# A change to a kernel

A Trainium2 kernel in raw Bass. Each change is traced through the code before it is run; then its result is given, and at the end why.

## The inputs

The reference program's inputs, by name, type and shape:

~~~text
x: float32 [64, 64, 1024]
cond_512: float32 [64, 128]
L0_cond_weights: float32 [4, 64, 64, 3]
L0_cond_biases: float32 [4, 64]
L0_cond_mod_w: float32 [4, 64, 128]
L0_cond_mod_b: float32 [4, 64]
L1_cond_weights: float32 [4, 64, 64, 3]
L1_cond_biases: float32 [4, 64]
L1_cond_mod_w: float32 [4, 64, 128]
L1_cond_mod_b: float32 [4, 64]
L2_cond_weights: float32 [4, 64, 64, 3]
L2_cond_biases: float32 [4, 64]
L2_cond_mod_w: float32 [4, 64, 128]
L2_cond_mod_b: float32 [4, 64]
L3_cond_weights: float32 [4, 64, 64, 3]
L3_cond_biases: float32 [4, 64]
L3_cond_mod_w: float32 [4, 64, 128]
L3_cond_mod_b: float32 [4, 64]
~~~

## The kernel

This version passes the check below. Parts that the changes do not touch are left out, as marked.

~~~python
from contextlib import ExitStack
import numpy as np
import concourse.bass as bass
from concourse import mybir
F32 = mybir.dt.float32
F32R = mybir.dt.float32r
ALU = mybir.AluOpType
ACT = mybir.ActivationFunctionType
IDENT = ACT.Identity
NB, C, L, SD = 64, 64, 1024, 128
NBLK, NLAY, K = 4, 4, 3
NL = NBLK * NLAY
SCALE = 1.0 / float(np.sqrt(C * K ** 2))
EPS = 1e-8
M = L // 2
# ... lines 16 to 20 left out
QS = 4
# ... lines 22 to 24 left out
NQ = NN // QS
V_LEAD, G_LEAD = 7, 4
V_LATE, G_LATE = {0: -3, 2: 1}, {1: 0}
NW = 2
# ... lines 29 to 31 left out
PARTS = (slice(2, 3), slice(0, 2), slice(3, 4))
NPART = len(PARTS)
BUILD = {36: 0, 40: 1}
BUILD_FIRST = {12: 0, 16: 1}
# ... lines 36 to 43 left out
WALL = OFF_W0 + 4 * C
NY, NO, NS_ = 8, 3, 8
YT, OT, ST = 0, NY * C, (NY + NO) * C
NSET = NS_ * C
HEAD = NB + 2 * NL + C
SMALL = HEAD + 7 * K + (8 + 3) * K
LT = {2: 0, 0: 1, 3: 2}
NJ = 7
RJ = slice(1, 6)
ALLBLUR = [1, 6, 15, 20, 15, 6, 1]
ZP, OP, VG, EP = 0, 2, 4, 6
LEFT, RIGHT = 0, 1
Z_L, Z_R2, Z_R1 = 0, 1, 2
Y_IN, Y_R2, Y_R1, Y_OUT, Y_RX = 0, 1, 2, 3, 4
P_R2, P_R1, P_L, Q_R2, Q_R1, Q_L, B_L, B_R = range(8)
S_R2, S_R1, S_OUT, S_L, S_R = range(5)
ENDS = ((0, 1), (M - 2, M - 1), (M - 1, M))
def blur_table():
    t = np.zeros((2 * C, NJ * K), np.float32)
    for half in range(2):
        for j in range(NJ):
# ... lines 65 to 84 left out
def build(nc, x, ends, pack, taps, w3in, small, sets, out):
    ctx = ExitStack()
    with ctx:
        def sb(name, shape, dt=F32):
            return ctx.enter_context(nc.sbuf_tensor(name, shape, dt))
        def sem(name):
            return ctx.enter_context(nc.semaphore(name))
        ps = ctx.enter_context(nc.psum_tensor("ps", [128, 8, 512], F32))
        pk = sb("pk", [128, NBLK, WALL])
        w3f = sb("w3f", [128, NBLK, 2, C])
        misc = sb("misc", [128, SMALL])
        beta = sb("beta", [128, NB])[:, :]
        w0h = sb("w0h", [128, NW, 4, C], F32R)
        w0l = sb("w0l", [128, NW, 4, C], F32R)
        w2h = sb("w2h", [128, NW, 4, C], F32R)
        w2l = sb("w2l", [128, NW, 4, C], F32R)
        w2d = sb("w2d", [128, NW, 4, C], F32R)
        rh = sb("rh", [128, NW, NJ, C], F32R)
        rl = sb("rl", [128, NW, NJ, C], F32R)
        w2dl = sb("w2dl", [128, NW, 4, C], F32R)
        rd = sb("rd", [128, NW, NJ, C], F32R)
        rdl = sb("rdl", [128, NW, NJ, C], F32R)
        names = ["S0", "T1", "bz", "bx", "E1", "E2", "D3", "ub", "sbb", "c3"]
        tab = {n: sb(f"t_{n}", [128, NBLK, NB]) for n in names}
        Bk = sb("Bk", [128, NBLK + 1, NB])
        X = sb("X", [128, NR * GS, XW])
        xh = [sb(f"xh{i}", [128, XW + 1], F32R) for i in range(3)]
        xl = [sb(f"xl{i}", [128, XW + 1], F32R) for i in range(3)]
        zh = [sb(f"zh{i}", [128, M + 4], F32R) for i in range(2)]
        zl = [sb(f"zl{i}", [128, M + 4], F32R) for i in range(2)]
        w3q = sb("w3q", [128, 2, QS, C])
# ... lines 116 to 123 stand in the diff
        xr = sb("xr", [128, 6, NB])
        xe = sb("xe", [128, 6, NB])
        ze = sb("ze", [128, 3, NB])
        yq = sb("yq", [128, 5, NB])
        ye = sb("ye", [128, 8, NB])
        se = sb("se", [128, 5, NB])
# ... lines 130 to 133 left out
        LC = NLAY * C
        scr = sb("scr", [128, LC * (K + 6) + 2 * NJ * C + 8 * C])
# ... lines 136 to 142 left out
        rf = [xcols(LC * (K + 6) + i * NJ * C, NJ * C).rearrange("p (j c) -> p j c", j=NJ) for i in range(2)]
        etmp = xcols(LC * (K + 6) + 2 * NJ * C, 8 * C).rearrange("p (j c) -> p j c", j=8)
# ... lines 145 to 159 left out
        s = {n: sem(f"s_{n}") for n in [
            "c_small", "w3in",
            "w2hi", "w0hi", "wl", "w2l", "w0l", "rp", "rf", "rhi", "rl", "rt", "rdd", "S0", "wsq", "w1t", "w2f", "wa2", "wa", "coef", "w0f", "wb", "w3rest",
            "ws", "wts", "Sp", "sq", "Dp", "var", "rcp", "var0", "sqrt", "e2", "warm",
            "Sp2", "sall", "wsq2", "sq2", "Dp2", "Dp01",
            "bv1", "bp1", "bv2", "bp2", "tabs",
# ... lines 166 to 172 stand in the diff
        s_pack = [sem(f"s_pack{k}") for k in range(NBLK)]
        s_taps = [sem(f"s_taps{k}") for k in range(NBLK)]
        s_sets = [sem(f"s_sets{k}") for k in range(NBLK)]
        NP = NR * GS // 2
        s_in = [sem(f"s_in{i}") for i in range(NP)]
        s_out = [sem(f"s_out{i}") for i in range(NP)]
# ... lines 179 to 186 left out
        def v_at(n):
            if n in V_LATE or n in V_LATE.values():
                return (V_LATE[n] + V_LEAD) // QS if n in V_LATE else None
            q, i = divmod(n + V_LEAD, QS)
            return q if i == 0 and 0 <= q < NQ else None
        def g_at(n):
            if n in G_LATE or n in G_LATE.values():
                return (G_LATE[n] + G_LEAD) // QS if n in G_LATE else None
            q, i = divmod(n + G_LEAD, QS)
# ... lines 196 to 207 left out
        def finished_at(n):
            first = (NBLK - 1) * NB
            start = first + EDGE_SLOT + EDGE_STEPS[-1] + 1
            done, at = [], first
            for i in range(start, n + 1):
                done = list(range(at, min(at + 4, i - 1, NN)))
                at += len(done)
# ... lines 215 to 230 left out
        def build_at(n):
            k, i = n // NB, n % NB
            at = [(0, BUILD_FIRST[n])] if n in BUILD_FIRST else []
            return at + ([(k + 1, BUILD[i])] if i in BUILD and k + 1 < NBLK else [])
# ... lines 235 to 241 left out
        def _(sp):
            def load(n):
                p, use = pair_of(n)
                st, k, b, sl = where(n)
                if use > 1:
                    sp.wait_ge(s_out[p], 32 * (use - 1))
                    if where(n - NR * GS)[1] < NBLK - 1:
                        sp.wait_ge(s["xr"], st - NR + 1)
                if k >= 1:
                    q, made = pair_of(n - NB)
                    sp.wait_ge(s_out[q], 32 * made)
                src = out if k else x
                sp.dma_start(X[:, sl:sl + 2, :], src[b:b + 2].rearrange("b p m -> p b m")).then_inc(s_in[p], 16)
            def store(n):
                p, use = pair_of(n)
                st, k, b, sl = where(n)
                if k < NBLK - 1:
                    sp.wait_ge(s["xnew"], n + 1)
                else:
                    sp.wait_ge(s["oed"], b + 1)
                if n == NN - 1:
                    sp.wait_ge(s["xlast"], 1)
                    sp.dma_start(out[b, :, 0:M // 2], X[:, sl, 0:M // 2]).then_inc(s["olast"], 16)
                    sp.wait_ge(s["xlast"], 2)
                    sp.dma_start(out[b, :, M // 2:XW], X[:, sl, M // 2:XW]).then_inc(s_out[p], 16)
                else:
                    sp.dma_start(out[b], X[:, sl, :]).then_inc(s_out[p], 16)
            sp.dma_start(misc[:, 0:HEAD], small[:, 0:HEAD]).then_inc(s["c_small"], 16)
            sp.dma_start(misc[:, HEAD:SMALL], small[:, HEAD:SMALL]).then_inc(s["coef"], 16)
            sp.dma_start(pk[:, 0, OFF_W2:OFF_WT], pack[0, :, OFF_W2:OFF_WT]).then_inc(s["w2f"], 16)
            sp.dma_start(pk[0:C, 0, OFF_WT + K * C:OFF_W1N], taps[0, 0:C, K * C:OFF_W1N - OFF_WT]).then_inc(s["wa"], 16)
            sp.dma_start(w3f[:, 0, :, :].rearrange("p j c -> p (j c)"), w3in[:, 0:2 * C]).then_inc(s["w3in"], 16)
            sp.dma_start(pk[:, 0, OFF_W0:WALL], taps[0, :, OFF_W0 - PACK:]).then_inc(s["w0f"], 16)
            load(0)
            load(2)
            sp.wait_ge(s["rhi"], 1)
            for h in range(2):
                sp.dma_start(rd[h * C:(h + 1) * C, 0, RJ].bitcast(F32), rh[0:C, 0, RJ].bitcast(F32)).then_inc(s["rdd"], 16)
# ... lines 280 to 285 stand in the diff
            for n in range(6, 2 * GS, 2):
                load(n)
            sp.dma_start(w3f[:, 1:, :, :].rearrange("p k j c -> p (k j c)"), w3in[:, 2 * C:]).then_inc(s["w3rest"], 16)
            for n in range(2 * GS, NR * GS, 2):
                load(n)
            for k in range(1, NBLK):
                sp.dma_start(pk[:, k, 0:PACK], pack[k]).then_inc(s_pack[k], 16)
                sp.dma_start(pk[:, k, PACK:WALL], taps[k]).then_inc(s_taps[k], 16)
                if k == 1:
                    sp.dma_start(xe[:, :, :], ends).then_inc(s["xend"], 16)
            for n in range(NN + 4):
                if n < NN and sets_at(n) is not None:
                    k = sets_at(n)
                    sp.wait_ge(s["eto"], k + 1)
                    sp.dma_start(pk[:, k, ST:ST + NSET], sets[k]).then_inc(s_sets[k], 16)
# ... lines 301 to 306 left out
            for n in range(NN - NR * GS, NN, 2):
                p, use = pair_of(n)
                sp.wait_ge(s_out[p], 32 * use)
            sp.wait_ge(s["olast"], 16)
        @block.tensor
        def _(pe):
            fl = ps[:, EP:EP + 2, :].rearrange("p k n -> p (k n)")
            def twice(at, n, a, b, first=True, last=True):
                for h in range(2):
                    m = pe.matmul(fl[h * C:(h + 1) * C, at:at + n], a, b, start=first, stop=last, skip_group_check=True)
# ... lines 317 to 372 left out
            def add(out_ap, a, b, first=False, last=False):
                return pe.matmul(out_ap, a, b, start=first, stop=last, skip_group_check=True)
            def conv0(n):
# ... lines 376 to 380 left out
                for d in range(2):
                    add(o, ah[:, 2 * d:2 * d + 2, :], h[:, d:d + M], first=(d == 0))
# ... lines 383 to 390 left out
            def convg(n):
                q, i, b = n // QS, n % QS, n % 2
                o, h, l = ps[:, OP + b, :], gh[n // 2 % 3][:, b], gl[n // 2 % 3][:, b]
                taps_at = [(2 * j, slice(ZPAD + d, ZPAD + d + M)) for j, d in enumerate((1, 0, -1, -2))]
                if n == NN - 1:
                    pe.wait_ge(s["zlo"], n + 1)
                    pe.wait_ge(s["xnew"], n - 1)
                    for part, name in ((0, "cglast"), (M // 2, "convg")):
                        for j, d in enumerate((1, 0, -1, -2)):
                            c, to = slice(ZPAD + d + part, ZPAD + d + part + M // 2), ps[:, EP if part else OP + b, part:part + M // 2]
                            add(to, h[:, 2 * j:2 * j + 2, :], zh[b][:, c], first=(j == 0))
# ... lines 402 to 406 left out
                if n == 0:
                    pe.wait_ge(s["ghs0"], 2)
                elif i % 2 == 0 or n == 1:
                    pe.wait_ge(s["ghs"], 2 * q + 1 + i // 2)
                if n >= 2:
                    pe.wait_ge(s["xnew"], n - 1)
                for j, c in taps_at:
                    add(o, h[:, j:j + 2, :], zh[b][:, c], first=(j == 0))
                    add(o, h[:, j:j + 2, :], zl[b][:, c])
                if n == 0:
                    pe.wait_ge(s["gl0"], 1)
                elif i % 2 == 0 or n == 1:
                    pe.wait_ge(s["gl"], 2 * q + 1 + i // 2)
# ... lines 420 to 422 left out
            def v_products(q):
                k = STEPS[q * QS // GS][1]
                wh, wl, wd, wdl = w2h[:, k % NW], w2l[:, k % NW], w2d[:, k % NW], w2dl[:, k % NW]
                a = ps[:, VG, :].rearrange("p (o s c) -> p o s c", o=2, s=QS)
                b = ps[:, VG + 1, 0:QS * C].rearrange("p (s c) -> p s c", s=QS)
                left, right = slice(0, 2), slice(2, 4)
                pe.wait_ge(s["w2l"], k + 1)
                if q >= 1:
                    pe.wait_ge(s["gp"], q)
                pe.wait_ge(s["w3h"], q + 1)
                add(a[:, 0], wh[:, left, :], w3h[:, 0], first=True)
                add(a[:, 0], wl[:, left, :], w3h[:, 0])
                add(a[:, 1], wh[:, right, :], w3h[:, 0])
                add(a[:, 1], wl[:, right, :], w3h[:, 0])
                pe.wait_ge(s["w3l"], q + 1)
                add(a[:, 0], wh[:, left, :], w3l[:, :, :])
                add(a[:, 1], wh[:, right, :], w3l[:, :, :])
                pe.wait_ge(s["wl"], k + 1)
                add(a[:, 1], wd[:, left, :], w3h[:, 1])
# ... lines 442 to 480 stand in the diff
                def at(bank, slot, n=1, rows=slice(0, 128)):
                    return ps[rows, bank, slot * NB:(slot + n) * NB]
                top, low = slice(0, C), slice(C, 128)
                if stage == 0:
                    pe.wait_ge(s["xg"], k + 1)
                    pe.wait_ge(s["bv2"], k + 1)
                    for d in range(2):
                        m = mm(at(EP, 0, 3), w0f[:, k, 2 * d:2 * d + 2, :], xe[:, 3 * d:3 * d + 3, :], d == 0, d == 1)
                    m.then_inc(s["zE"], 1)
                elif stage == 1:
# ... lines 491 to 494 left out
                    for to, slot, of, first, last in ((Y_R2, 2, Z_R1, True, False), (Y_R2, 6, Z_R2, False, True),
                                                      (Y_R1, 4, Z_R1, True, True), (Y_OUT, 0, Z_L, True, True)):
                        mm(at(EP + 1, to, 1, top), yt[:, k, slot, :], ze[:, of, :], first, last)
                        mm(at(EP + 1, to, 1, low), yt[:, k, slot + 1, :], ze[:, of, :], first, last)
                    mm(at(EP + 1, Y_RX, 1, top), yt[:, k, 6, :], ze[:, Z_R1, :], True, True)
                    mm(at(EP + 1, Y_RX, 1, low), yt[:, k, 1, :], ze[:, Z_R1, :], True, False)
                    mm(at(EP + 1, Y_IN, 1, top), yt[:, k, 2, :], ze[:, Z_L, :], True, True)
                    mm(at(EP + 1, Y_RX, 1, low), yt[:, k, 5, :], ze[:, Z_R2, :], False, True).then_inc(s["yE"], 1)
                elif stage == 2:
# ... lines 504 to 508 left out
                    mm(at(EP, S_R2, 3), st_[:, k, 0:2, :], ye[:, P_R2:P_L + 1, :], True, False)
                    mm(at(EP, S_R2, 3), st_[:, k, 2:4, :], ye[:, Q_R2:Q_L + 1, :], False, True)
                    mm(at(EP, S_L), st_[:, k, 4:6, :], ye[:, B_L, :], True, True)
                    mm(at(EP, S_R), st_[:, k, 6:8, :], ye[:, B_R, :], True, True).then_inc(s["sE"], 1)
                else:
                    pe.wait_ge(s["se"], k + 1)
                    pe.wait_ge(s["eto"], k + 1)
                    mm(at(EP + 1, LEFT, 1, top), ot[:, k, 0, :], se[:, S_L, :], True, True)
                    mm(at(EP + 1, LEFT, 1, low), ot[:, k, 0, :], se[:, S_OUT, :], True, False)
                    mm(at(EP + 1, RIGHT, 1, top), ot[:, k, 0, :], se[:, S_R2, :], True, False)
                    mm(at(EP + 1, LEFT, 1, low), ot[:, k, 1, :], se[:, S_L, :], False, True)
                    mm(at(EP + 1, RIGHT, 1, top), ot[:, k, 1, :], se[:, S_R1, :], False, True)
                    mm(at(EP + 1, RIGHT, 1, low), ot[:, k, 2, :], se[:, S_R, :], True, True).then_inc(s["oE"], 1)
# ... lines 522 to 525 left out
            pe.wait_ge(s["z0"], 1)
            for n in range(NN):
# ... lines 528 to 536 left out
                if g_at(n) is not None and n not in G_LATE:
                    g_products(g_at(n))
                k, stage = edge_at(n)
                if k is not None and stage < 3:
# ... lines 541 to 545 left out
                if k is not None and stage == 3:
# ... lines 547 to 551 left out
                if v_at(n) is not None:
                    v_products(v_at(n))
        @block.scalar
        def _(act):
# ... lines 556 to 561 left out
            def w2hi(k):
                if k >= NW:
                    act.wait_ge(s["V"], (k - NW + 1) * NB // QS)
                act.activation(w2h[:, k % NW], w2f[:, k], ACT.Copy)
                for h in range(2):
                    ins = act.activation(w2d[h * C:(h + 1) * C, k % NW], w2f[0:C, k], ACT.Copy)
                ins.then_inc(s["w2hi"], 1)
            def w0hi(k):
                if k >= NW:
                    act.wait_ge(s["conv0"], (k - NW + 1) * NB)
                act.activation(w0h[:, k % NW], w0f[:, k], ACT.Copy).then_inc(s["w0hi"], 1)
            def rhi(k):
                act.wait_ge(s["rf"], k + 1)
                if k >= NW:
# ... lines 576 to 581 stand in the diff
            def w2lows():
                act.wait_ge(s["w2l"], 1)
                for h in range(2):
                    ins = act.activation(w2dl[h * C:(h + 1) * C, 0], w2l[0:C, 0].bitcast(F32), ACT.Copy)
                ins.then_inc(s["wl"], 1)
            def root(l, count):
                act.wait_ge(s["rcp"], count)
                act.activation(dall[:, l, :], tmp[:, l, :], ACT.Sqrt).then_inc(s["sqrt"], 1)
            def setup(k, stage):
# ... lines 591 to 597 left out
                elif stage == RECIP:
                    root(slice(0, NLAY), k + NPART)
# ... lines 600 to 602 left out
            def xhi(n):
# ... lines 604 to 612 left out
                act.activation(xh[n % 3][:, 0:XW], X[:, sl, :], ACT.Copy, scale=tab["S0"][:, k, b:b + 1]) \
                    .then_inc(s["xhi"], 1)
            def zhi(n):
# ... lines 616 to 623 left out
                act.activation(zh[n % 2][:, ZPAD:ZPAD + M], ps[:, ZP + n % 2, :], IDENT,
                               bias=tab["bx"][:, k, b:b + 1]).then_inc(s["zhi"], 1)
# ... lines 626 to 630 left out
            def w3hi(q):
                act.wait_ge(s["w3q"], q + 1)
                if q >= 1:
                    act.wait_ge(s["V"], q)
                act.activation(w3h[:, :, :, :], w3q[:, :, :, :], ACT.Copy).then_inc(s["w3h"], 1)
            def vhi(q):
                act.wait_ge(s["vf"], q + 1)
# ... lines 638 to 644 stand in the diff
                    act.wait_ge(s["convg"], 2 * (h - 2))
                src, dst = gp[:, 2 * (h % 2):2 * (h % 2) + 2, :, :], gh[h % 3]
                act.activation(dst[:, :, 0:8:2, :], src, ACT.Copy).then_inc(s["gh"], 1)
                act.activation(dst[C:128, :, 1:8:2, :], src[0:C], ACT.Copy)
                act.activation(dst[0:C, :, 1:6:2, :], src[C:128, :, 1:4, :], ACT.Copy).then_inc(s["ghs"], 1)
            def ghi_first(i):
                act.wait_ge(s["gp0"], i + 1)
                src, dst, of = gp[:, i], gh[0][:, i], "" if i else "0"
                act.activation(dst[:, 0:8:2, :], src, ACT.Copy).then_inc(s["gh" + of], 1)
                odd = act.activation(dst[C:128, 1:8:2, :], src[0:C], ACT.Copy)
                if i:
                    odd = act.activation(dst[0:C, 1:6:2, :], src[C:128, 1:4, :], ACT.Copy)
                odd.then_inc(s["ghs" + of], 1)
# ... lines 658 to 663 left out
            act.activation(ssq[:, 2, :], ps[0:C, EP, 2 * NB:3 * NB], ACT.Square, bias=vec[0:C, 2:3]).then_inc(s["sq2"], 1)
# ... lines 665 to 669 left out
            act.activation(w2h[:, 0], w2f[:, 0], ACT.Copy).then_inc(s["w2hi"], 1)
# ... lines 671 to 674 left out
            act.activation(tab["S0"][:, 0, :], sall[:, 0, :], ACT.Copy).then_inc(s["S0"], 1)
            for h in range(2):
                act.activation(w2d[h * C:(h + 1) * C, 0], w2f[0:C, 0], ACT.Copy)
# ... lines 678 to 681 left out
            for layers in (PARTS[1], PARTS[2]):
                act.activation(var[:, layers, :], ps[:, EP + 1, layers.start * NB:layers.stop * NB]
                               .rearrange("p (l b) -> p l b", b=NB), IDENT, bias=eps[:, 0:1], scale=SCALE * SCALE) \
                    .then_inc(s["var0"], 1)
            act.wait_ge(s["w0f"], 16)
            w0hi(0)
            rhi(0).then_inc(s["rhi"], 1)
            xhi(0)
# ... lines 690 to 696 stand in the diff
            zhi(1)
            ghi_first(1)
            ghi(1)
# ... lines 700 to 709 stand in the diff
                    zhi(n + 1)
                for half in range(2):
                    if n - 1 - half >= 0 and g_at(n - 1 - half) is not None:
                        ghi(2 * g_at(n - 1 - half) + half)
                if v_at(n - 1) is not None:
                    vhi(v_at(n - 1))
                k, stages = setup_at(n)
                for stage in stages:
                    setup(k, stage)
                if v_at(n + 1) is not None:
                    w3hi(v_at(n + 1))
                if where(n)[1] == NBLK - 1:
# ... lines 722 to 728 stand in the diff
                dve.wait_ge(s["dve_set"], chain[0])
            def bc(a, n):
                return a.unsqueeze(2).broadcast_to([a.shape[0], a.shape[1], n])
            fl = ps[:, EP:EP + 2, :].rearrange("p k n -> p (k n)")
            def recip(l, count):
                if count > NPART:
                    dve.wait_ge(s["var"], count - NPART)
                dve.reciprocal(tmp[:, l, :], var[:, l, :]).then_inc(s["rcp"], 1)
            def styles(k):
                dve.tensor_copy(tab["S0"][:, k, :], sall[:, 0, :]).then_inc(s["S0"], 1)
            def newton(l, count):
                dve.wait_ge(s["sqrt"], count)
                a, b, c = tmp[:, l, :], dall[:, l, :], var[:, l, :]
                link(dve.scalar_tensor_tensor(a, b, -0.5 * SCALE, b, ALU.mult, ALU.mult))
                link(dve.tensor_tensor(a, a, c, ALU.mult))
                link(dve.scalar_tensor_tensor(b, a, 1.5 * SCALE, b, ALU.add, ALU.mult))
            def setup(k, stage):
                T = {n: t[:, k, :] for n, t in tab.items()}
                mb, bi = vec[:, 4 * k:4 * k + 4], [vec[:, NL + 4 * k + l:NL + 4 * k + l + 1] for l in range(NLAY)]
                def ch(a):
                    return a.broadcast_to([128, NB])
                if stage == SQUARES:
                    dve.wait_ge(s["wsq"], k + 1)
                    link(dve.tensor_tensor(wsum, wsq[:, :, 0, :], wsq[:, :, 1, :], ALU.add))
                    dve.tensor_tensor(wsum, wsum, wsq[:, :, 2, :], ALU.add).then_inc(s["ws"], 1)
                elif stage == STYLE:
                    dve.wait_ge(s["Sp"], k + 1)
                    link(dve.tensor_tensor(sall, fl[:, 0:4 * NB].rearrange("p (l b) -> p l b", l=NLAY), bc(mb, NB), ALU.add))
# ... lines 757 to 762 left out
                elif stage == RECIP:
                    recip(slice(0, NLAY), k + NPART)
                elif stage == NEWTON:
                    newton(slice(0, NLAY), k + NPART)
                    dve.tensor_tensor(T["E2"], sall[:, 3, :], dall[:, 2, :], ALU.mult).then_inc(s["e2"], 1)
                elif stage == TABLES:
                    link(dve.scalar_tensor_tensor(tmp[:, 0, :], var[:, 0, :], 1.0 / (SCALE * SCALE), dall[:, 0, :],
                                                  ALU.mult, ALU.mult))
                    dve.tensor_tensor(T["T1"], dall[:, 0, :], dall[:, 1, :], ALU.mult)
                    dve.tensor_tensor(T["E1"], sall[:, 2, :], sall[:, 1, :], ALU.mult)
                    link(dve.tensor_tensor(T["bz"], tmp[:, 0, :], ch(bi[0]), ALU.mult))
                    dve.tensor_copy(T["D3"], dall[:, 3, :])
                    link(dve.scalar_tensor_tensor(T["ub"], sall[:, 2, :], 2.0, ch(bi[1]), ALU.mult, ALU.mult))
# ... lines 776 to 778 left out
                elif stage in (R_TAP0, R_TAP1, R_TAP2):
                    t = stage - R_TAP0
                    w = w1T[:, k, t, :].unsqueeze(1).broadcast_to([128, 5, C])
                    link(dve.tensor_tensor(rf[min(t, 1)][:, RJ], w, bc(coef.rearrange("p (j t) -> p j t", t=K)[:, RJ, t], C),
                                           ALU.mult))
                    if t == 1:
                        link(dve.tensor_tensor(rf[0][:, RJ], rf[0][:, RJ], rf[1][:, RJ], ALU.add))
                    elif t == 2:
                        dve.tensor_tensor(rf[0][:, RJ], rf[0][:, RJ], rf[1][:, RJ], ALU.add).then_inc(s["rf"], 1)
                elif stage == SPLIT_W:
                    dve.wait_ge(s["w2hi"], k + 1)
                    dve.wait_ge(s["w0hi"], k + 1)
                    dve.tensor_tensor(w0l[:, k % NW], w0f[:, k], w0h[:, k % NW].bitcast(F32), ALU.subtract).then_inc(s["w0l"], 1)
                    dve.tensor_tensor(w2l[:, k % NW], w2f[:, k], w2h[:, k % NW].bitcast(F32), ALU.subtract).then_inc(s["w2l"], 1)
                    for h in range(2):
                        ins = dve.tensor_tensor(w2dl[h * C:(h + 1) * C, k % NW], w2f[0:C, k], w2h[0:C, k % NW].bitcast(F32), ALU.subtract)
# ... lines 795 to 800 stand in the diff
                                                rh[0:C, k % NW, RJ].bitcast(F32), ALU.subtract)
                    ins.then_inc(s["rt"], 1)
                elif stage == BIAS_U:
                    dve.wait_ge(s["bp1"], k + 1)
                    if k >= 1:
                        dve.tensor_tensor(T["bx"], fl[:, NB:2 * NB], T["bz"], ALU.add)
                    link(dve.tensor_tensor(bv[:, 1, :], fl[0:C, 0:NB], T["E2"][0:C], ALU.mult))
                    dve.tensor_tensor(bv[:, 1, :], bv[:, 1, :], T["sbb"][0:C], ALU.add).then_inc(s["bv2"], 1)
                elif stage == BIAS_S:
                    dve.wait_ge(s["bp2"], k + 1)
                    if k < NBLK - 1:
                        dve.wait_ge(s["Sp"], k + 2)
                    link(dve.tensor_tensor(T["c3"], fl[:, 4 * NB:5 * NB], T["D3"], ALU.mult))
                    link(dve.tensor_tensor(beta, T["c3"], ch(bi[3]), ALU.add))
                    link(dve.tensor_scalar(T["c3"], T["c3"], -1.0, None, ALU.mult))
# ... lines 816 to 818 left out
            link(dve.memset(eps[:, :], EPS))
            def xlo(n):
                st, k, b, sl = where(n)
                dve.wait_ge(s["xhi"], n + 1)
                dve.scalar_tensor_tensor(xl[n % 3][:, 0:XW], X[:, sl, :], tab["S0"][:, k, b:b + 1],
                                         xh[n % 3][:, 0:XW].bitcast(F32), ALU.mult, ALU.subtract).then_inc(s["xlo"], 1)
            def zlo(n):
                st, k, b, sl = where(n)
                dve.wait_ge(s["zhi"], n + 1)
                dve.scalar_tensor_tensor(zl[n % 2][:, ZPAD:ZPAD + M], ps[:, ZP + n % 2, :], tab["bx"][:, k, b:b + 1],
                                         zh[n % 2][:, ZPAD:ZPAD + M].bitcast(F32), ALU.add, ALU.subtract) \
                    .then_inc(s["zlo"], 1)
            def xnew(n):
# ... lines 832 to 835 left out
                dve.scalar_tensor_tensor(X[:, sl, 0:M], ps[:, OP + n % 2, :], tab["D3"][:, k, b:b + 1], X[:, sl, 0:M],
                                         ALU.mult, ALU.add).then_inc(s["xnew"], 1)
            def xlast():
# ... lines 839 to 841 left out
                for part, name in ((0, "cglast"), (1, "convg")):
                    dve.wait_ge(s[name], 1 if part == 0 else n + 1)
                    c = slice(M // 2, M) if part else slice(0, M // 2)
                    dve.scalar_tensor_tensor(X[:, sl, c], ps[:, EP if part else OP + n % 2, c], tab["D3"][:, k, b:b + 1], X[:, sl, c],
                                             ALU.mult, ALU.add).then_inc(s["xlast"], 1)
            def vfull(q):
                st, k, b, sl = where(q * QS)
                dve.wait_ge(s["V"], q + 1)
                if q >= 1:
                    dve.wait_ge(s["vl"], q)
                e = tab["E1"][:, k, b:b + QS].unsqueeze(1).unsqueeze(3).broadcast_to([128, 3, QS, C])
                pv = ps[:, VG:VG + 2, :].rearrange("p k (o s c) -> p (k o) s c", s=QS, c=C)[:, 0:3]
                dve.tensor_tensor(vf[:, :, :, :], pv, e, ALU.mult).then_inc(s["vf"], 1)
# ... lines 855 to 872 stand in the diff
                dve.tensor_tensor(dst[:, :, 0:8:2, :], gp[:, 2 * (h % 2):2 * (h % 2) + 2, :, :],
                                  gh[h % 3][:, :, 0:8:2, :].bitcast(F32), ALU.subtract).then_inc(s["glr"], 1)
                dve.wait_ge(s["glr"], h + 1)
                dve.tensor_copy(dst[C:128, :, 1:8:2, :], dst[0:C, :, 0:8:2, :].bitcast(F32))
                dve.tensor_copy(dst[0:C, :, 1:6:2, :], dst[C:128, :, 2:8:2, :].bitcast(F32)).then_inc(s["gl"], 1)
            def edge(k, stage):
                def t(name, n):
                    return tab[name][:, k, :].unsqueeze(1).broadcast_to([128, n, NB])
                def got(bank, n):
                    return ps[:, bank, 0:n * NB].rearrange("p (e s) -> p e s", s=NB)
# ... lines 883 to 901 left out
            def w3first():
                dve.wait_ge(s["w3in"], 16)
                e = tab["E2"][:, 0, 0:QS].unsqueeze(1).unsqueeze(3).broadcast_to([128, 2, QS, C])
                w = w3f[:, 0, :, :].unsqueeze(2).broadcast_to([128, 2, QS, C])
                dve.tensor_tensor(w3q[:, :, :, :], w, e, ALU.mult).then_inc(s["w3q"], 1)
            def w3first_low():
                dve.wait_ge(s["w3h"], 1)
                hi = w3h[:, :, :, :].bitcast(F32)
                dve.tensor_tensor(w3l[:, :, :], w3q[:, 0], hi[:, 0], ALU.subtract)
                dve.tensor_tensor(w3h[C:128, 1], w3q[C:128, 1], hi[C:128, 1], ALU.subtract).then_inc(s["w3l"], 1)
            def glo_first(i):
                of = "" if i else "0"
                dve.wait_ge(s["gh" + of], 1)
                src, hi, dst = gp[:, i], gh[0][:, i], gl[0][:, i]
                dve.tensor_tensor(dst[:, 0:8:2, :], src, hi[:, 0:8:2, :].bitcast(F32), ALU.subtract).then_inc(s["glr" + of], 1)
                dve.wait_ge(s["glr" + of], 1)
                dve.tensor_copy(dst[C:128, 1:8:2, :], dst[0:C, 0:8:2, :].bitcast(F32))
                dve.tensor_copy(dst[0:C, 1:6:2, :], dst[C:128, 2:8:2, :].bitcast(F32)).then_inc(s["gl" + of], 1)
            def first_var(layers):
                lo, hi = 512 + layers.start * NB, 512 + layers.stop * NB
                link(dve.tensor_scalar(var[:, layers, :], fl[:, lo:hi].rearrange("p (l b) -> p l b", b=NB),
                                       SCALE * SCALE, EPS, ALU.mult, ALU.add))
            def first_tables():
                link(dve.scalar_tensor_tensor(T0["ub"], sall[:, 2, :], 2.0, bias0[1], ALU.mult, ALU.mult))
# ... lines 926 to 928 left out
            T0 = {n: t[:, 0, :] for n, t in tab.items()}
            bias0 = [vec[:, NL + l:NL + l + 1].broadcast_to([128, NB]) for l in range(NLAY)]
# ... lines 931 to 948 left out
            dve.tensor_tensor(w2l[:, 0], w2f[:, 0], w2h[:, 0].bitcast(F32), ALU.subtract).then_inc(s["w2l"], 1)
# ... lines 950 to 952 left out
            dve.tensor_tensor(rf[0][:, RJ], rf[0][:, RJ], rf[1][:, RJ], ALU.add).then_inc(s["rf"], 1)
# ... lines 954 to 959 left out
            dve.tensor_tensor(T0["T1"], dall[:, 0, :], dall[:, 1, :], ALU.mult)
# ... lines 961 to 964 left out
            gscale(0, slice(0, 1)).then_inc(s["gp0"], 1)
            zlo(0)
            dve.wait_ge(s["gh0"], 1)
            dve.tensor_copy(gh[0][0:C, 0, 1:6:2, :], gh[0][C:128, 0, 2:8:2, :].bitcast(F32)).then_inc(s["ghs0"], 1)
            gscale(0, slice(1, 2)).then_inc(s["gp0"], 1)
            glo_first(0)
            gscale(0, slice(2, 4)).then_inc(s["gp"], 1)
# ... lines 972 to 979 left out
            link(dve.tensor_copy(T0["D3"], dall[:, 3, :]))
# ... lines 981 to 984 left out
            gscale(1).then_inc(s["gp"], 1)
            xlo(4)
            for n in range(2, NN):
# ... lines 988 to 992 left out
                if v_at(n - 1) is not None:
                    vlo(v_at(n - 1))
                if edge_at(n)[0] is not None:
# ... lines 996 to 1005 left out
                for half in range(2):
                    if n - 1 - half >= 0 and g_at(n - 1 - half) is not None:
                        glo(2 * g_at(n - 1 - half) + half)
                if v_at(n) is not None:
                    vfull(v_at(n))
                if g_at(n) is not None:
                    gscale(g_at(n)).then_inc(s["gp"], 1)
            xlast()
        @block.gpsimd
        def _(pool):
            counts, open_ = {"w3q": 1, "w3l": 1, "rp": 2}, {}
            def sig(ins, name="chp", by=1):
                ins.then_inc(s[name], by)
                counts[name] = open_[name] = counts.get(name, 0) + by
# ... lines 1020 to 1023 left out
            def link(ins):
                sig(ins)
                fence()
            def pads(a, cols):
                link(pool.memset(a[:, cols].bitcast(F32), 0.0))
            sig(pool.memset(warm[:, :], 0.0), "warm")
            for a in (zh[0], zh[1], zl[0], zl[1]):
                for cols in (slice(0, ZPAD), slice(ZPAD + M, ZPAD + M + 2)):
# ... lines 1032 to 1037 stand in the diff
            pool.wait_ge(s["coef"], 16)
            pool.wait_ge(s["w1t"], 16)
            pool.wait_ge(s["rp"], 2)
            w = w1T[:, 0, 2, :].unsqueeze(1).broadcast_to([128, 5, C])
            c = coef.rearrange("p (j t) -> p j t", t=K)[:, RJ, 2].unsqueeze(2).broadcast_to([128, 5, C])
            link(pool.tensor_tensor(etmp[:, RJ], w, c, ALU.mult))
            sig(pool.tensor_tensor(rf[1][:, RJ], rf[1][:, RJ], etmp[:, RJ], ALU.add), "rp")
            pool.wait_ge(s["rf"], 1)
            pool.wait_ge(s["w0hi"], 1)
            sig(pool.tensor_tensor(w0l[:, 0], w0f[:, 0], w0h[:, 0].bitcast(F32), ALU.subtract), "w0l")
            pool.wait_ge(s["rhi"], 1)
            sig(pool.tensor_tensor(rl[:, 0, RJ], rf[0][:, RJ], rh[:, 0, RJ].bitcast(F32), ALU.subtract), "rl")
            def w3s(q):
                st, k, b, sl = where(q * QS)
                if k >= 1:
                    pool.wait_ge(s["e2"], k)
                    pool.wait_ge(s["w3rest"], 16)
                pool.wait_ge(s["w3l"], q)
                e = tab["E2"][:, k, b:b + QS].unsqueeze(1).unsqueeze(3).broadcast_to([128, 2, QS, C])
                w = w3f[:, k, :, :].unsqueeze(2).broadcast_to([128, 2, QS, C])
                sig(pool.tensor_tensor(w3q[:, :, :, :], w, e, ALU.mult), "w3q")
            def w3lo(q):
                pool.wait_ge(s["w3h"], q + 1)
                fence()
                hi = w3h[:, :, :, :].bitcast(F32)
                link(pool.tensor_tensor(w3h[C:128, 1], w3q[C:128, 1], hi[C:128, 1], ALU.subtract))
                sig(pool.tensor_tensor(w3l[:, :, :], w3q[:, 0], hi[:, 0], ALU.subtract), "w3l")
            def build(k, i):
                if i == 0:
# ... lines 1067 to 1071 left out
                    pool.wait_ge(s["rl"], k + 1)
# ... lines 1073 to 1075 left out
                of = (slice(0, NY), slice(NY, NY + NO))[i]
                n = of.stop - of.start
                for t in range(K):
                    w = src[:, t, :].unsqueeze(1).broadcast_to([128, n, C])
                    c = ecoef[:, of, t].unsqueeze(2).broadcast_to([128, n, C])
                    link(pool.tensor_tensor(etmp[:, 0:n] if t else dst, w, c, ALU.mult))
                    if t:
                        sig(pool.tensor_tensor(dst, dst, etmp[:, 0:n], ALU.add), ("ety", "eto")[i] if t == K - 1 else "chp")
                        fence()
            def tap_sums(k):
# ... lines 1086 to 1091 left out
                link(pool.tensor_tensor(wts[:, :, :], wT[:, k, :, 0, :], wT[:, k, :, 1, :], ALU.add))
                sig(pool.tensor_tensor(wts[:, :, :], wts[:, :, :], wT[:, k, :, 2, :], ALU.add), "wts")
            def per_sample(name, k, cols):
                return tab[name][:, k, :].unsqueeze(1).broadcast_to([128, cols, NB])
            def gather(st):
# ... lines 1097 to 1099 left out
                for i, (a, b) in enumerate(ENDS):
                    sig(pool.tensor_copy(xr[:, i:6:3, g * GS:(g + 1) * GS], xv[:, :, a:b + 1].rearrange("p s c -> p c s")),
# ... lines 1102 to 1129 left out
                sig(pool.tensor_tensor(ze[:, :, :], ze[:, :, :], per_sample("T1", k, 3), ALU.mult), "ze")
# ... lines 1131 to 1153 left out
            def edge_apply(st):
# ... lines 1155 to 1162 left out
                at, to = xv[C:128, :, 0:M:M - 1], xv[0:C, :, 1:M + 1:M - 1]
# ... lines 1164 to 1168 left out
            def finish(n):
# ... lines 1170 to 1176 left out
                at, to = X[C:128, sl, 0:M:M - 1], X[0:C, sl, 1:M + 1:M - 1]
# ... lines 1178 to 1182 left out
            pool.wait_ge(s["gl0"], 1)
# ... lines 1184 to 1211 left out
def kernel(**inputs):
# ... lines 1213 to 1229 left out
    ends = np.ascontiguousarray(xin[:, :, [a for a, b in ENDS] + [b for a, b in ENDS]].transpose(1, 2, 0))
# ... lines 1231 to 1269 left out
    got = np.asarray(r.results[0]["out_x"])
# ... lines 1271 to 1274 left out
~~~

## The check

Each version is built for the chip and then run in the instruction-level simulator with its race detector on. The run must end, and the outputs must be finite and agree with the reference within bounds. A version can fail by a data race, a semaphore race, a deadlock, NaN or inf, wrong values, a read of memory that it has not written, or a refusal by the build. The simulator fills memory that was never written with NaN and refuses most reads of bytes that still belong to an earlier tile.

## Change 1, to the kernel above

~~~diff
--- before.py
+++ after.py
@@ -116,8 +116,8 @@
         w3h = sb("w3h", [128, 2, QS, C], F32R)
         w3l = sb("w3l", [128, QS, C], F32R)
         vf = sb("vf", [128, 3, QS, C])
-        vh = sb("vh", [128, 4, QS, C], F32R)
-        vl = sb("vl", [128, 2, QS, C], F32R)
+        vh = sb("vh", [128, 5, QS, C], F32R)
+        vl = sb("vl", [128, 3, QS, C], F32R)
         gp = sb("gp", [128, QS, 4, C])
         gh = [sb(f"gh{i}", [128, QS // 2, 8, C], F32R) for i in range(3)]
         gl = [sb(f"gl{i}", [128, QS // 2, 8, C], F32R) for i in range(3)]
@@ -166,7 +166,7 @@
             "z0", "bx0", "idle",
             "xhi", "xlo", "conv0", "zhi", "zlo", "convg", "cglast", "xnew", "xlast", "olast",
             "xb", "oed", "ety", "eto",
-            "w3q", "w3h", "w3l", "V", "vf", "vh", "vh2", "vl", "G", "gp0", "gp", "gh0", "ghs0", "glr0", "gl0", "gh", "ghs", "glr", "gl",
+            "w3q", "w3h", "w3l", "V", "vf", "vh", "vh2", "vl", "vends", "G", "gx", "gp0", "gp", "gh0", "ghs0", "glr0", "gl0", "gh", "ghs", "glr", "gl",
             "xend", "xr", "xg", "zE", "zv", "ze", "yE", "yv", "ye", "sE", "sv", "se", "oE", "ov", "en",
             "eap",
             "dve_set", "chp"]}
@@ -280,6 +280,8 @@
             sp.wait_ge(s["rl"], 1)
             for h in range(2):
                 sp.dma_start(rdl[h * C:(h + 1) * C, 0, RJ].bitcast(F32), rl[0:C, 0, RJ].bitcast(F32)).then_inc(s["rdd"], 16)
+            for a in (rh, rl):
+                sp.dma_start(a[C:128, 0, NJ - 1].bitcast(F32), a[0:C, 0, NJ - 2].bitcast(F32)).then_inc(s["rdd"], 16)
             load(4)
             sp.dma_start(pk[C:128, 0, OFF_WT:OFF_W1N], taps[0, C:128, 0:OFF_W1N - OFF_WT]).then_inc(s["wb"], 16)
             sp.dma_start(pk[:, 0, OFF_W1N:OFF_W0], taps[0, :, OFF_W1N - PACK:OFF_W0 - PACK]).then_inc(s["wb"], 16)
@@ -442,39 +444,33 @@
                 add(a[:, 1], wdl[:, left, :], w3h[:, 1], last=True)
                 add(b, wd[:, right, :], w3h[:, 1], first=True)
                 add(b, wdl[:, right, :], w3h[:, 1], last=True).then_inc(s["V"], 1)
-            def g_pairs():
-                for jw in range(NJ - 1):
-                    for sg in range(4):
-                        for o in range(3):
-                            if 4 * sg - 2 * o - 6 == 2 * jw - 8:
-                                sr = 3 - sg
-                                yield jw, o, ps[:, VG + sr // 2, sr % 2 * QS * C:(sr % 2 + 1) * QS * C], sr // 2, o < 2 and (jw, sg) != (0, 0)
             def g_products(q):
                 k = STEPS[q * QS // GS][1]
                 h, l, d, dl = rh[:, k % NW], rl[:, k % NW], rd[:, k % NW], rdl[:, k % NW]
+                outer, fifth, inner, split = (ps[:, VG + i // 2, i % 2 * QS * C:(i % 2 + 1) * QS * C] for i in range(4))
+                ends = slice(1, NJ, 5)
+                pairs = ((inner, slice(3, 5), 0), (inner, slice(2, 4), 1), (fifth, slice(4, 6), 1), (split, slice(5, 1, -3), 0))
+                alone = ((inner, slice(1, 3), 4), (fifth, slice(3, 5), 4), (split, slice(0, 2), 3))
                 pe.wait_ge(s["rl"], k + 1)
                 pe.wait_ge(s["vh"], q + 1)
-                seen = set()
-                for jw, o, at, bank, both in g_pairs():
-                    if both:
-                        add(at, h[:, jw:jw + 2, :], vh[:, o, :, :], first=bank not in seen)
-                        add(at, l[:, jw:jw + 2, :], vh[:, o, :, :])
-                        seen.add(bank)
+                for i, (at, j, o) in enumerate(pairs):
+                    add(at, h[:, j, :], vh[:, o, :, :], first=i in (0, 2))
+                    add(at, l[:, j, :], vh[:, o, :, :])
                 pe.wait_ge(s["vl"], q + 1)
-                for jw, o, at, bank, both in g_pairs():
-                    if both:
-                        add(at, h[:, jw:jw + 2, :], vl[:, o, :, :])
+                for at, j, o in pairs:
+                    add(at, h[:, j, :], vl[:, o, :, :])
                 if k == 0:
                     if q == 0:
-                        pe.wait_ge(s["rdd"], 64)
+                        pe.wait_ge(s["rdd"], 96)
                 else:
                     pe.wait_ge(s["rt"], k)
-                for jw, o, at, bank, both in g_pairs():
-                    if not both:
-                        add(at, d[:, jw:jw + 2, :], vh[:, o + 1, :, :], first=bank not in seen)
-                        m = add(at, dl[:, jw:jw + 2, :], vh[:, o + 1, :, :])
-                        seen.add(bank)
-                m.then_inc(s["G"], 1)
+                for at, j, o in alone:
+                    add(at, d[:, j, :], vh[:, o, :, :])
+                    add(at, dl[:, j, :], vh[:, o, :, :])
+                add(outer, h[:, ends, :], vh[:, 2, :, :])
+                add(outer, l[:, ends, :], vh[:, 2, :, :])
+                pe.wait_ge(s["vends"], q + 1)
+                add(outer, h[:, ends, :], vl[:, 2, :, :]).then_inc(s["G"], 1)
             def edge(k, stage):
                 def mm(out_ap, w, a, first, last):
                     return pe.matmul(out_ap, w, a, start=first, stop=last, skip_group_check=True)
@@ -576,6 +572,7 @@
                     act.wait_ge(s["G"], (k - NW + 1) * NB // QS)
                 return act.activation(rh[:, k % NW, RJ], rf[0][:, RJ], ACT.Copy)
             def rdouble(k):
+                act.activation(rh[C:128, k % NW, NJ - 1], rf[0][0:C, NJ - 2], ACT.Copy)
                 for h in range(2):
                     ins = act.activation(rd[h * C:(h + 1) * C, k % NW, RJ], rf[0][0:C, RJ], ACT.Copy)
                 ins.then_inc(s["rhi"], 1)
@@ -638,7 +635,12 @@
                 if q >= 1:
                     act.wait_ge(s["G"], q)
                 act.activation(vh[:, 0:2, :, :], vf[:, 0:2, :, :], ACT.Copy).then_inc(s["vh"], 1)
-                act.activation(vh[0:C, 2:4, :, :], vf[0:C, 1:3, :, :], ACT.Copy).then_inc(s["vh2"], 1)
+                act.activation(vh[C:128, 2, :, :], vf[0:C, 2, :, :], ACT.Copy)
+                act.activation(vh[0:C, 2:5, :, :], vf[0:C, 0:3, :, :], ACT.Copy).then_inc(s["vh2"], 1)
+            def vends(q):
+                act.wait_ge(s["vl"], q + 1)
+                act.activation(vl[0:C, 2, :, :], vl[0:C, 0, :, :].bitcast(F32), ACT.Copy)
+                act.activation(vl[C:128, 2, :, :], vh[C:128, 4, :, :].bitcast(F32), ACT.Copy).then_inc(s["vends"], 1)
             def ghi(h):
                 act.wait_ge(s["gp"], h // 2 + 1)
                 if h >= 3:
@@ -690,7 +692,9 @@
             root(PARTS[1], 2)
             vhi(0)
             xhi(1)
+            vends(0)
             zhi(0)
+            act.wait_ge(s["z0"], 1)
             ghi_first(0)
             w3hi(1)
             xhi(2)
@@ -700,10 +704,13 @@
             vhi(1)
             root(PARTS[2], 3)
             zhi(2)
+            vends(1)
             xhi(3)
             xhi(4)
             w3hi(2)
             for n in range(2, NN):
+                if n > 2 and v_at(n - 2) is not None:
+                    vends(v_at(n - 2))
                 if n + 3 < NN:
                     xhi(n + 3)
                 if n + 1 < NN:
@@ -722,7 +729,7 @@
                     xb(n)
         @block.vector
         def _(dve):
-            chain = [0]
+            chain, scaled = [0], [0]
             def link(ins):
                 chain[0] += 1
                 ins.then_inc(s["dve_set"], 1)
@@ -795,6 +802,7 @@
                     ins.then_inc(s["wl"], 1)
                 elif stage == SPLIT_R:
                     dve.wait_ge(s["rhi"], k + 1)
+                    dve.tensor_tensor(rl[C:128, k % NW, NJ - 1], rf[0][0:C, NJ - 2], rh[0:C, k % NW, NJ - 2].bitcast(F32), ALU.subtract)
                     dve.tensor_tensor(rl[:, k % NW, RJ], rf[0][:, RJ], rh[:, k % NW, RJ].bitcast(F32), ALU.subtract).then_inc(s["rl"], 1)
                     for h in range(2):
                         ins = dve.tensor_tensor(rdl[h * C:(h + 1) * C, k % NW, RJ], rf[0][0:C, RJ],
@@ -855,18 +863,24 @@
             def vlo(q):
                 hi = vh[:, :, :, :].bitcast(F32)
                 dve.wait_ge(s["vh"], q + 1)
-                dve.tensor_tensor(vl[:, :, :, :], vf[:, 0:2], hi[:, 0:2], ALU.subtract)
+                dve.tensor_tensor(vl[:, 0:2], vf[:, 0:2], hi[:, 0:2], ALU.subtract)
                 dve.wait_ge(s["vh2"], q + 1)
-                dve.tensor_tensor(vh[C:128, 2:4], vf[0:C, 1:3], hi[0:C, 2:4], ALU.subtract).then_inc(s["vl"], 1)
+                dve.tensor_tensor(vh[C:128, 3:5], vf[0:C, 1:3], hi[0:C, 3:5], ALU.subtract).then_inc(s["vl"], 1)
             def gscale(q, part=None):
                 st, k, b, sl = where(q * QS)
                 dve.wait_ge(s["G"], q + 1)
                 if q >= 1:
                     dve.wait_ge(s["ghs"], 2 * q)
                 pg = ps[:, VG:VG + 2, :].rearrange("p k (o s c) -> p s (k o) c", s=QS, c=C)
-                t1 = tab["T1"][:, k, b:b + QS].unsqueeze(2).unsqueeze(3).broadcast_to([128, QS, 4, C])
                 c = part or slice(0, QS)
-                return dve.tensor_tensor(gp[:, c], pg[:, c], t1[:, c], ALU.mult)
+                t1 = tab["T1"][:, k, b:b + QS].unsqueeze(2).unsqueeze(3).broadcast_to([128, QS, 4, C])[:, c]
+                top, low = slice(0, C), slice(C, 128)
+                dve.tensor_tensor(gp[:, c, 1:4], pg[:, c, 1:4], t1[:, :, 1:4], ALU.mult).then_inc(s["gx"], 1)
+                scaled[0] += 1
+                dve.tensor_tensor(gp[top, c, 0], pg[low, c, 0], t1[low, :, 0], ALU.mult)
+                dve.wait_ge(s["gx"], scaled[0])
+                dve.tensor_tensor(gp[top, c, 1], gp[top, c, 1], gp[top, c, 3], ALU.add)
+                return dve.tensor_tensor(gp[top, c, 3], pg[top, c, 0], t1[top, :, 0], ALU.mult)
             def glo(h):
                 dve.wait_ge(s["gh"], h + 1)
                 dst = gl[h % 3]
@@ -1032,6 +1046,7 @@
                     pads(a, cols)
             for a in gh + gl:
                 link(pool.memset(a[0:C, :, 7, :].bitcast(F32), 0.0))
+            link(pool.memset(gp[C:128, :, 0, :], 0.0))
             sig(pool.memset(ye[0:C, Q_R1, :], 0.0), "z0")
             for a in (rh, rl, rd, rdl):
                 link(pool.memset(a[:, :, 0:NJ:NJ - 1, :].bitcast(F32), 0.0))
~~~

### Trace

**Step 1. Hunks in order.**
- `vh` grows from 4 to 5 slots and `vl` from 2 to 3. The semaphores `vends` and `gx` are new.
- SP gets two DMAs: slot 5 of the top half of `rh` and `rl`, buffer 0, goes to slot 6 of the low half. Each increments `rdd` by 16.
- `g_pairs` is replaced by `pairs`, `alone` and `outer` in banks VG and VG+1. The `rdd` wait becomes 96, and PE waits on `vends`.
- `rdouble` writes `rh[C:128, k % NW, 6]`. `vhi` writes `vh` slots 2 to 4 differently. ACT gets `vends(q)` calls and a `z0` wait.
- DVE: `SPLIT_R` writes `rl[C:128, .., 6]`, `vlo` uses the moved slots, and `gscale` becomes four instructions.
- Pool clears `gp[C:128, :, 0, :]` before `z0`.

**Step 2. What the old loop computed.** With `jw = 2*sg - o + 1`, output m = 2sg (top) or 2sg+1 (low) sums slot m+1-o of R with V slot o. `gp` slot is 3-sg. Write Rt/Rl and Vt/Vl for the top and low halves. Slots 0 and 6 are zero.
- G0 = Rt1·Vt0 (+ Rl1·Vl0), G1 = slot2·o0 + Rt1·Vt1, G2 = slot3·o0 + slot2·o1 + Rt1·Vt2.
- G3 = slot4·o0 + slot3·o1 + Rt2·Vt2, G4 = slot5·o0 + slot4·o1 + Rt3·Vt2.
- G5 = slot5·o1 + Rt4·Vt2, G6 = Rt5·Vt2, G7 = 0.

The old exception `(jw, sg) != (0, 0)` used only the top copy for slot 1 with o=1. That is right only if Rl1 is zero. Seven blur taps with three weight taps give nine taps: five even ones on top and four odd ones low, which fits. The body of `blur_table` is left out, so Rl1=0 is inferred from the passing code.

**Step 3. New products.**
- `inner`: slots (3,4)·o0, (2,3)·o1, d(1,2)·`vh[4]`. Top is G2, low is G3.
- `fifth`: (4,5)·o1, d(3,4)·`vh[4]`. Top is G4 without slot5·o0, low is G5.
- `split`: `slice(5, 1, -3)` gives 5, 2. Top is slot5·o0; low is slot2·o0 plus Rt1·Vt1 from d(0,1)·`vh[3]`, hence G1. Rd0 is zero.
- `outer`: slots 1, 6 with `vh[2]`, top Vt0 and low Vt2. Top is Rt1·Vt0 + Rl1·Vt2 = G0. Low is Rt6·Vt0 + Rl6·Vt2, and Rl6 is now Rt5, hence G6.

No term of the eight sums is lost or doubled.

**Step 4. Accumulate flags.** Does `first=i in (0, 2)` clear something live? i=0 clears VG+1, i=1 adds to inner, i=2 clears VG at fifth, and i=3 writes split in VG+1 without first. The Trainium skill's PSUM page says a clear covers the whole bank and that a later write without it overwrites where the bit is clear. Split starts at cleared columns 256..511. Outer starts at columns 0..255 of VG, cleared at i=2. No clear follows a partial sum.

**Step 5. `gscale` placement.** `gp` slots 1:4 take fifth, inner, split. `gp[top,0]` takes `pg[low,0]` = G6. `gp[top,1] += gp[top,3]` completes G4. Then `gp[top,3] = pg[top,0]` = G0. Low 3 is G1, and low 0 is G7 = 0 by the memset. The table factor is read from the low half for G6, so T1 must be equal in both halves; the doubled PSUM rows made by `twice` indicate that.

The shapes agree for c = slice(0,1): [128,1,3,C] against `t1[:, :, 1:4]`. Inputs: the second op has one PSUM and one SBUF input, and the add has both SBUF inputs at partition 0. Only one PSUM input occurs in each.

**Step 6. DVE hazards inside `gscale`.** The add reads what op 1 wrote. Op 1 increments `gx`, and `scaled` is 1, 2, 3, then one more per call, so the wait covers it. The last op overwrites `gp[top,3]` after the add read it, with no link. That is a write after a read on one strict FIFO, whose next op starts after the pipe drains; the measured hazard in the skill is read after write. Op 1's write to that slot was already awaited. This leaves some residue for the detector but no demonstrated race. `gp` is signalled by the last op, so V(q+1) overwrites the banks after all PSUM reads.

**Step 7. `vh` and `vl`.** ACT fills slots 0:2 (`vh`), then low 2 and top 2:5 (`vh2`). DVE awaits `vh2` and writes low 3:5 from `vf` 1:3 minus top 3:5, matching slots v1, v2. PE reads slots 2 to 4 only after `vl`, which follows `vh2`. `vends(q)` copies `vl[0:C,0]` and `vh[C:128,4]`, which are lo(v0) and lo(v2), matching `vh[2]`.

Can DVE overwrite these while ACT reads? `vlo(q+1)` needs `vh` ≥ q+2, and ACT issued that after G ≥ q+1, which PE signalled after `vends` ≥ q+1. PE's read of `vl[2]` for q is also before G. Both orders hold.

**Step 8. `vends` counts.** `v_at`: n=0 gives 1, n=2 gives 2, n=5 gives 3, n=245 gives 63. Calls: 0 and 1 in the prologue; loop n=4 gives 2, n=7 gives 3, n=247 gives 63. n=2 is excluded by `n > 2`, so q=1 is not repeated. G(2) on PE is at n=4, G(3) at n=8. ACT's `vends(2)` comes just after iteration 3, where `vhi(2)`, already required, sits. `w3hi` at n=3 looks up `v_at(4)`, which is None. `setup_at(3)` is left out.

**Step 9. Prologue deadlock?** `vends(0)` stands before `zhi(0)`. DVE's `zlo(0)` follows `gscale(0)`, which needs G, which needed `vlo(0)`. So `vlo(0)` does not depend on `zhi(0)`. `vends(1)` stands before `xhi(3)`. `vlo(1)` lies in omitted lines, but must precede `gscale(1)`. If `xlo(3)` preceded it there would be a cycle; the printed lines do not show that.

**Step 10. R slot 6.** The DMAs follow `rhi` ≥ 1 and `rl` ≥ 1. Pool signals `rl` after its linked memsets of slots 0 and 6, so the zero cannot land later. Total `rdd` is 6·16 = 96, the full count, and PE waits before the slot 6 read. For k=1..3, `rhi(k)` waits on G from k=2, `rdouble` signals `rhi`, and `SPLIT_R` writes low 6 before signalling `rl`. Buffer 1's memset precedes through `rp` and `rf`.

**Step 11. `gp` zero and the build.** The memset is linked before `z0`, and ACT now waits on `z0` before `ghi_first(0)`; DVE reads after `gh0`. Negative slot step -192 elements is representable for weights, though whether the builder takes such a slice is not stated. Growth is 2 KiB; the total cannot be formed.

**Step 12. Weighing.** No fault follows from printed lines. The remaining risks are the negative slice, the unlinked overwrite of `gp[top,3]`, space, and the hidden place of `vlo(1)`. The riskiest new access is PE's read of `vl[:, 2]`, closed by `pe.wait_ge(s["vends"], q + 1)`. The forecast is a pass.

Verdict before the run: it passes the check (chance of passing: 77 in 100).

### Result

The version was refused by the build.

~~~text
AssertionError: matmul: the stationary operand (lhsT) lowers to [[896, 128], [-192, 2], [1, 64]], which must be a [K, M] pattern with exactly one free dimension (got 3 dims including the partition dim); slice or rearrange lhsT so its free dims merge (the compiler back end: "RHS AP can only have one free dimension")
  line 313, in build: @block.tensor
  line 520, in _: g_products(0)
  line 457, in g_products: add(at, h[:, j, :], vh[:, o, :, :], first=i in (0, 2))
  line 376, in add: return pe.matmul(out_ap, a, b, start=first, stop=last, skip_group_check=True)
~~~

## Trying a fix

The build refuses a stationary operand lowered to [[896, 128], [-192, 2], [1, 64]]. The row of 896 elements is `NW*NJ*C`; -192 is three slots of 64 backwards, from `slice(5, 1, -3)` in `pairs`, new in this change. Step 1 in the slots merges into one run of 128; slots 5 and 2 cannot merge. The sign is not the point: `ends = slice(1, NJ, 5)` gives a step of 320 and would be refused next, in the `outer` products. A repair that keeps each pair in one product has to supply both pairs as neighbouring slots. In `rh` and `rl`, slot 0 is not read, so the low-half copy of slot 5 can move there, making `outer` slots 0 and 1 with its halves exchanged in `gscale`. Slot 6 then holds a copy of slot 2 beside slot 5. This keeps every product 128 columns wide; 64-column halves would need float32r outputs starting at partition 64.

~~~diff
--- before.py
+++ after.py
@@ -282,5 +282,6 @@
                 sp.dma_start(rdl[h * C:(h + 1) * C, 0, RJ].bitcast(F32), rl[0:C, 0, RJ].bitcast(F32)).then_inc(s["rdd"], 16)
             for a in (rh, rl):
-                sp.dma_start(a[C:128, 0, NJ - 1].bitcast(F32), a[0:C, 0, NJ - 2].bitcast(F32)).then_inc(s["rdd"], 16)
+                sp.dma_start(a[C:128, 0, 0].bitcast(F32), a[0:C, 0, NJ - 2].bitcast(F32)).then_inc(s["rdd"], 16)
+                sp.dma_start(a[:, 0, NJ - 1].bitcast(F32), a[:, 0, 2].bitcast(F32)).then_inc(s["rdd"], 16)
             load(4)
             sp.dma_start(pk[C:128, 0, OFF_WT:OFF_W1N], taps[0, C:128, 0:OFF_W1N - OFF_WT]).then_inc(s["wb"], 16)
@@ -449,6 +450,6 @@
                 h, l, d, dl = rh[:, k % NW], rl[:, k % NW], rd[:, k % NW], rdl[:, k % NW]
                 outer, fifth, inner, split = (ps[:, VG + i // 2, i % 2 * QS * C:(i % 2 + 1) * QS * C] for i in range(4))
-                ends = slice(1, NJ, 5)
-                pairs = ((inner, slice(3, 5), 0), (inner, slice(2, 4), 1), (fifth, slice(4, 6), 1), (split, slice(5, 1, -3), 0))
+                ends, apart = slice(0, 2), slice(NJ - 2, NJ)
+                pairs = ((inner, slice(3, 5), 0), (inner, slice(2, 4), 1), (fifth, slice(4, 6), 1))
                 alone = ((inner, slice(1, 3), 4), (fifth, slice(3, 5), 4), (split, slice(0, 2), 3))
                 pe.wait_ge(s["rl"], k + 1)
@@ -462,5 +463,5 @@
                 if k == 0:
                     if q == 0:
-                        pe.wait_ge(s["rdd"], 96)
+                        pe.wait_ge(s["rdd"], 128)
                 else:
                     pe.wait_ge(s["rt"], k)
@@ -468,4 +469,7 @@
                     add(at, d[:, j, :], vh[:, o, :, :])
                     add(at, dl[:, j, :], vh[:, o, :, :])
+                add(split, h[:, apart, :], vh[:, 0, :, :])
+                add(split, l[:, apart, :], vh[:, 0, :, :])
+                add(split, h[:, apart, :], vl[:, 0, :, :])
                 add(outer, h[:, ends, :], vh[:, 2, :, :])
                 add(outer, l[:, ends, :], vh[:, 2, :, :])
@@ -573,5 +577,6 @@
                 return act.activation(rh[:, k % NW, RJ], rf[0][:, RJ], ACT.Copy)
             def rdouble(k):
-                act.activation(rh[C:128, k % NW, NJ - 1], rf[0][0:C, NJ - 2], ACT.Copy)
+                act.activation(rh[C:128, k % NW, 0], rf[0][0:C, NJ - 2], ACT.Copy)
+                act.activation(rh[:, k % NW, NJ - 1], rf[0][:, 2], ACT.Copy)
                 for h in range(2):
                     ins = act.activation(rd[h * C:(h + 1) * C, k % NW, RJ], rf[0][0:C, RJ], ACT.Copy)
@@ -803,5 +808,6 @@
                 elif stage == SPLIT_R:
                     dve.wait_ge(s["rhi"], k + 1)
-                    dve.tensor_tensor(rl[C:128, k % NW, NJ - 1], rf[0][0:C, NJ - 2], rh[0:C, k % NW, NJ - 2].bitcast(F32), ALU.subtract)
+                    dve.tensor_tensor(rl[C:128, k % NW, 0], rf[0][0:C, NJ - 2], rh[0:C, k % NW, NJ - 2].bitcast(F32), ALU.subtract)
+                    dve.tensor_tensor(rl[:, k % NW, NJ - 1], rf[0][:, 2], rh[:, k % NW, 2].bitcast(F32), ALU.subtract)
                     dve.tensor_tensor(rl[:, k % NW, RJ], rf[0][:, RJ], rh[:, k % NW, RJ].bitcast(F32), ALU.subtract).then_inc(s["rl"], 1)
                     for h in range(2):
@@ -878,8 +884,8 @@
                 dve.tensor_tensor(gp[:, c, 1:4], pg[:, c, 1:4], t1[:, :, 1:4], ALU.mult).then_inc(s["gx"], 1)
                 scaled[0] += 1
-                dve.tensor_tensor(gp[top, c, 0], pg[low, c, 0], t1[low, :, 0], ALU.mult)
+                dve.tensor_tensor(gp[top, c, 0], pg[top, c, 0], t1[top, :, 0], ALU.mult)
                 dve.wait_ge(s["gx"], scaled[0])
                 dve.tensor_tensor(gp[top, c, 1], gp[top, c, 1], gp[top, c, 3], ALU.add)
-                return dve.tensor_tensor(gp[top, c, 3], pg[top, c, 0], t1[top, :, 0], ALU.mult)
+                return dve.tensor_tensor(gp[top, c, 3], pg[low, c, 0], t1[low, :, 0], ALU.mult)
             def glo(h):
                 dve.wait_ge(s["gh"], h + 1)
~~~

All stationary slot slices now have step 1 and merge. The `split` products move behind the `rdd` wait, because slot 6 of buffer 0 comes by DMA; eight DMAs give 128. Later blocks fill slots 0 and 6 before `rhi` and `rl` count. The bank clears at i=0 and i=2 stay. Remaining risks are the unlinked overwrite of `gp[top, c, 3]`, the hidden place of `vlo(1)`, and left-out readers of slots 0 or 6. A pass is more likely than not. Chance of passing: 75 in 100.

The patched version failed with a data race.

~~~text
RaceCondition: Single-core race (core 0)
WRITE(gp) without proper synchronization with prior op READ(gp) which is DVE instruction #33, but this WRITE is only synchronized with DVE instructions through #31.
Prior Instruction I-13857 : DVE TensorTensor wait:S[s_gx]>=1 out=[dt.float32@gp_set+64:[[1024, 64], [1, 64]]] in=[dt.float32@gp_set+64:[[1024, 64], [1, 64]], dt.float32@gp_set+192:[[1024, 64], [1, 64]]] op=AluOpType.add 
Current Instruction I-13858 : DVE TensorTensor out=[dt.float32@gp_set+192:[[1024, 64], [1, 64]]] in=[dt.float32@ps_set+264192:[[4096, 64], [1, 64]], dt.float32@t_T1_set+16384:[[256, 64], [1, 1], [0, 64]]] op=AluOpType.mult  update:S[s_gp0]++1
~~~

### A second try, on top of the first

The first fault is gone: the stationary slices build, and a race they hid now shows in `gscale`, which step 6 of the trace noticed and judged harmless. The prior instruction is the add of `gp[top, c, 1]` and `gp[top, c, 3]`, reading `gp_set+192`, slot 3; it is DVE #33. The current one multiplies bank columns by T1 and writes that slot, having waited only for #31, the multiply that raised `gx` to 1. The add raises no semaphore and nothing is awaited after it, so queue order alone stands between read and overwrite. The first patch changed only which half feeds this write. One repair is to let the add signal its completion and have the last multiply wait for it. Counting the add on `gx`, two per call, does so with the counter `scaled` already there.

~~~diff
--- before.py
+++ after.py
@@ -886,5 +886,7 @@
                 dve.tensor_tensor(gp[top, c, 0], pg[top, c, 0], t1[top, :, 0], ALU.mult)
                 dve.wait_ge(s["gx"], scaled[0])
-                dve.tensor_tensor(gp[top, c, 1], gp[top, c, 1], gp[top, c, 3], ALU.add)
+                dve.tensor_tensor(gp[top, c, 1], gp[top, c, 1], gp[top, c, 3], ALU.add).then_inc(s["gx"], 1)
+                scaled[0] += 1
+                dve.wait_ge(s["gx"], scaled[0])
                 return dve.tensor_tensor(gp[top, c, 3], pg[low, c, 0], t1[low, :, 0], ALU.mult)
             def glo(h):
~~~

Each `gscale` call now raises `gx` twice and waits twice, all on DVE, so the counts 1, 2, 3, 4 cannot skip and no deadlock arises. The overwrite of slot 3 follows the completed add. Only DVE uses `gx` in the printed lines. Still open are the values, the new writes of slots 0 and 6 by ACT and DVE in later blocks, and the order of `vlo(1)` in left-out lines, so a pass is likely but not sure. Chance of passing: 76 in 100.

The patched version passed the check.

The run confirms that the build takes the new slices, that the race on `gp` is gone and that the outputs agree; the patched version was not run on a chip. For the check, the patch cures both faults and keeps the change whole. By the model of held Vector instructions on the Trainium skill's VectorE page, the last multiply would be held on a chip until the add had finished, because its PSUM input starts in another quadrant than the PSUM input read before it. The second wait therefore answers the detector, and no chip fault is shown for that pair. Two waits also changed: `split` now stands behind the `rdd` or `rt` wait, though for k ≥ 1 `rl` already covers its slots, and DVE waits once more per `gscale` call.

## Why change 1 failed

The deciding rule comes from the message: once lowered, the stationary operand may have only one free dimension. Before the change `g_pairs` took `jw:jw + 2`, always two adjacent slots, so the rule was met without being stated.

The second rule comes from the race report. On one DVE queue, the check asks that an instruction that overwrites what the one before it reads be ordered after that reader's completion by a wait or an explicit drain, and the detector does not take queue order in its place. Before the change `gscale` was a single multiply, so no DVE instruction inside it overwrote `gp` behind a reader.

On a chip. The build refuses this version, so no program exists and nothing reaches a chip.

The trace in hindsight. Step 11 went wrong. It said "Negative slot step -192 elements is representable for weights, though whether the builder takes such a slice is not stated", and step 12 still said "No fault follows from printed lines", which was false, and forecast a pass. It judged the sign and size of the step but never asked how many free dimensions remain once the operand is lowered. Step 12 listed the negative slice and the unlinked overwrite of `gp[top,3]` among the remaining risks, yet named PE's read of `vl[:, 2]` as the riskiest new access; the two listed risks were what failed, one after the other.

Step 3 had the slots for both stepped pairs, 5 and 2 for `split`, 1 and 6 for `outer`, but no step wrote out either pattern.

Step 6 saw the overwrite and let it go because it took the pipe drain to cover a write after a read. The check asks a different question, whether a wait or an explicit drain orders the pair, and the step itself left "some residue for the detector".

The printed code gave a hint. The old products used `h[:, jw:jw + 2, :]`, and `conv0` and `convg` use `ah[:, 2 * d:2 * d + 2, :]` and `h[:, 2 * j:2 * j + 2, :]`, all adjacent slots. The change was the first printed place to put a stepped slot slice in the weights' position, which called for its own legality check.

To carry over. When a change picks matmul weights by a stepped slice over slots, write the lowered [step, count] list of the stationary operand and check that its free dimensions merge into one, as this builder's message demands. Slots that are not adjacent can be supplied as a copy laid side by side, as in this repair, or taken by one matmul per slot, as the float32 `edge` products of stages 1 and 3 do. When one instruction becomes several on a shared buffer, check that a wait or an explicit drain orders each overwrite after the last reader, even when both are on the DVE queue.
